# Last batch's layer-norm statistics: the variance-plus-epsilon step moved from the Pool engine to the Vector engine, with the mean read straight from the aggregated statistics

A Trainium2 kernel in raw Bass, reviewed for correctness before it was run.

## The reference

~~~python
import numpy as np
import jax
import jax.numpy as jnp
def _softmax(x, axis=-1):
    return jax.nn.softmax(x, axis=axis)
def _gelu(x):
    return jax.nn.gelu(x, approximate=True)
def _silu(x):
    return jax.nn.silu(x)
def _sigmoid(x):
    return jax.nn.sigmoid(x)
def _layernorm(x, axis=-1, eps=1e-05):
    m = jnp.mean(x, axis=axis, keepdims=True)
    v = jnp.var(x, axis=axis, keepdims=True)
    return (x - m) / jnp.sqrt(v + eps)
def _scatter_add(tgt, idx, src, axis=0):
    return tgt.at[idx].add(src)
def _segment_sum(src, seg, n):
    return jax.ops.segment_sum(src, seg, n)
kernel_name = 'mk_sandwich_d1_jaxref_r4_2e9ffb'
def setup_inputs(seed: int=0):
    np.random.seed(seed)
    _w = jnp.asarray
    def _L0_attn_setup():
        import math
        import jax, jax.numpy as jnp
        import numpy as np
        N_HEADS = 16
        D_EMBED = 256
        key = jax.random.key(seed)
        ks = jax.random.split(key, 5)
        b, l, d = (2, 512, D_EMBED)
        return {'x': jax.random.normal(ks[0], (b, l, d), dtype=jnp.float32), 'w_in': jax.random.normal(ks[1], (3 * d, d), dtype=jnp.float32) * 0.02, 'b_in': jax.random.normal(ks[2], (3 * d,), dtype=jnp.float32) * 0.02, 'w_out': jax.random.normal(ks[3], (d, d), dtype=jnp.float32) * 0.02, 'b_out': jax.random.normal(ks[4], (d,), dtype=jnp.float32) * 0.02}
    _L0_attn_in = _L0_attn_setup()
    def _L0_ffn_setup():
        import jax, jax.numpy as jnp
        import numpy as np
        B, S, D, F, E, R = (4, 512, 256, 1024, 8, 4)
        key = jax.random.key(seed)
        ks = jax.random.split(key, 8)
        s_in = 1.0 / np.sqrt(D)
        s_ff = 1.0 / np.sqrt(F)
        return {'hidden_states': jax.random.normal(ks[0], (B, S, D), jnp.float32), 'gate_W': jax.random.normal(ks[1], (E, D), jnp.float32) * s_in, 'gate_b': jnp.zeros((E,), jnp.float32), 'wi_W': jax.random.normal(ks[2], (F, D), jnp.float32) * s_in, 'wi_b': jnp.zeros((F,), jnp.float32), 'wo_W': jax.random.normal(ks[3], (D, F), jnp.float32) * s_ff, 'wo_b': jnp.zeros((D,), jnp.float32), 'lora_A': jax.random.normal(ks[4], (E, R, D), jnp.float32) * s_in, 'lora_B': jax.random.normal(ks[5], (E, F, R), jnp.float32) * 0.02}
    _L0_ffn_in = _L0_ffn_setup()
    _d = {'L0_attn_x': _L0_attn_in['x'], 'L0_attn_w_in': _L0_attn_in['w_in'], 'L0_attn_b_in': _L0_attn_in['b_in'], 'L0_attn_w_out': _L0_attn_in['w_out'], 'L0_attn_b_out': _L0_attn_in['b_out'], 'L0_ffn_gate_W': _L0_ffn_in['gate_W'], 'L0_ffn_gate_b': _L0_ffn_in['gate_b'], 'L0_ffn_wi_W': _L0_ffn_in['wi_W'], 'L0_ffn_wi_b': _L0_ffn_in['wi_b'], 'L0_ffn_wo_W': _L0_ffn_in['wo_W'], 'L0_ffn_wo_b': _L0_ffn_in['wo_b'], 'L0_ffn_lora_A': _L0_ffn_in['lora_A'], 'L0_ffn_lora_B': _L0_ffn_in['lora_B']}
    _x0 = _d['L0_attn_x']
    _d['L0_attn_x'] = jax.random.normal(jax.random.fold_in(jax.random.key(seed), 1), (8, 512, 256), dtype=_x0.dtype)
    del _x0
    return _d
def reference(L0_attn_x, L0_attn_w_in, L0_attn_b_in, L0_attn_w_out, L0_attn_b_out, L0_ffn_gate_W, L0_ffn_gate_b, L0_ffn_wi_W, L0_ffn_wi_b, L0_ffn_wo_W, L0_ffn_wo_b, L0_ffn_lora_A, L0_ffn_lora_B):
    def _L0_attn_ref(x, w_in, b_in, w_out, b_out):
        import math
        import jax, jax.numpy as jnp
        import numpy as np
        N_HEADS = 16
        D_EMBED = 256
        b, l, d = x.shape
        h = N_HEADS
        scale = 1.0 / math.sqrt(d // h)
        x_proj = (x @ w_in.T + b_in).reshape(b, l, h, -1)
        q, k, v = jnp.split(x_proj, 3, axis=-1)
        att = jnp.einsum('blhd,bmhd->blmh', q, k) * scale
        att = jax.nn.softmax(att, axis=2)
        opt = jnp.einsum('blmh,blhd->blhd', att, v).reshape(b, l, d)
        return opt @ w_out.T + b_out
    def _L0_ffn_ref(hidden_states, gate_W, gate_b, wi_W, wi_b, wo_W, wo_b, lora_A, lora_B):
        import jax, jax.numpy as jnp
        import numpy as np
        B, S, D, F, E, R = (4, 512, 256, 1024, 8, 4)
        x = hidden_states
        logits = jnp.einsum('bsd,ed->bse', x, gate_W) + gate_b
        top1 = jnp.argmax(jax.nn.softmax(logits, axis=-1), axis=-1)
        base = jnp.einsum('bsd,fd->bsf', x, wi_W) + wi_b
        out = jnp.zeros_like(x)
        for i in range(lora_A.shape[0]):
            lora = jnp.einsum('bsr,fr->bsf', jnp.einsum('bsd,rd->bsr', x, lora_A[i]), lora_B[i])
            inter = jax.nn.relu(base + lora)
            expert_out = jnp.einsum('bsf,df->bsd', inter, wo_W) + wo_b
            mask = (top1 == i).astype(x.dtype)[..., None]
            out = out + mask * expert_out
        return out
    x = L0_attn_x
    x = x + _layernorm(_L0_attn_ref(_layernorm(x, axis=-1), L0_attn_w_in, L0_attn_b_in, L0_attn_w_out, L0_attn_b_out), axis=-1)
    x = x + _layernorm(_L0_ffn_ref(_layernorm(x, axis=-1), L0_ffn_gate_W, L0_ffn_gate_b, L0_ffn_wi_W, L0_ffn_wi_b, L0_ffn_wo_W, L0_ffn_wo_b, L0_ffn_lora_A, L0_ffn_lora_B), axis=-1)
    return x
_drawn_inputs = setup_inputs
def setup_inputs(seed=0):
    import zlib
    import numpy as np
    out = dict(_drawn_inputs(seed))
    spreads = {'L0_ffn_gate_b': (0.0, 0.1), 'L0_ffn_wi_b': (0.0, 0.1), 'L0_ffn_wo_b': (0.0, 0.1)}
    factors = {}
    for name, (base, spread) in spreads.items():
        noise = np.random.default_rng([zlib.crc32(name.encode()), seed]).standard_normal(out[name].shape)
        drawn = base * np.exp(spread * noise) if base else spread * noise
        out[name] = jnp.asarray(drawn.astype(out[name].dtype))
    for name, factor in factors.items():
        out[name] = (out[name] * factor).astype(out[name].dtype)
    return out
~~~

## The kernel before

This version passed the check below.

Parts that the change does not touch are left out, as marked.

~~~python
from contextlib import ExitStack
import numpy as np
import concourse.bass as bass
from concourse import mybir
F32 = mybir.dt.float32
F32R = mybir.dt.float32r
ALU = mybir.AluOpType
ACT = mybir.ActivationFunctionType
AX_X = mybir.AxisListType.X
B, L, D, H, F, E, R = 8, 512, 256, 16, 1024, 8, 4
NT = L // 128
EPS = 1e-5
QK = (0, 2, 1, 3)
PIECES = 3
XB = 5
PAIRS = 32
IDLE, FULL = (25, 6, 4), (5, 20, 26, 31, 36, 38, 42, 46, 60, 68, 72, 75, 77, 81, 86, 87, 94, 95, 97, 100, 102, 103,
                           104, 105, 109, 110, 112, 116, 121, 126)
NS = 5
GATE_STEPS, MASK_STEPS = 10, 4
CONSTS, LATE = 11, 23
ALL, HALVES = (0, 1, 2, 3), ((0, 1), (2, 3))
def flat(ap):
    return ap.rearrange("p a b -> p (a b)")
def sandwich(nc, x, wqk, wv, bqk, wout, wgate, wi, lora, wib, wo, bfree, bg, ident, out):
    with ExitStack() as ctx:
        def sb(name, shape, dt=F32):
            return ctx.enter_context(nc.sbuf_tensor(name, shape, dt))
        def sem(name):
            return ctx.enter_context(nc.semaphore(name))
        ps = [ctx.enter_context(nc.psum_tensor(f"ps{i}", [128, 512], F32)) for i in range(NS)]
        pu = [ctx.enter_context(nc.psum_tensor(f"pu{i}", [128, 512], F32)) for i in range(8 - NS)]
# ... lines 33 to 56 left out
        ones_r = sb("ones_r", [128, 128], F32R)
        halves = sb("halves", [128, NT])
        w8 = sb("w8", [128, NT, E])
        nmax = sb("nmax", [128, 8])
# ... lines 61 to 63 left out
        st6 = [sb(f"st6_{i}", [128, NT, 6]) for i in range(3)]
        mv = [sb(f"mv_{i}", [128, NT, 2]) for i in range(3)]
        nmr = [sb(f"nmr_{i}", [128, 3, NT]) for i in range(3)]
        gs = sb("gs", [128, NT, 40])
        g8 = sb("g8", [128, 6, NT, E])
# ... lines 69 to 76 left out
        wo_st = xb[:, 2:4].rearrange("p x t d -> p (x t d)").rearrange("p (f d) -> p f d", f=8)
        lst = flat(y2[0:98])
        rl = flat(inter[0:1, 0, 0:2, :])
        gT = oT[0:80, 0, :]
        yT_last = xnT
        x_loaded = [sem(f"x_loaded{i}") for i in range(XB)]
        x0_loaded = [sem(f"x0_loaded{t}") for t in range(NT)]
        wqk_loaded, id_loaded, bqk_loaded, wv_loaded = sem("wqk_l"), sem("id_l"), sem("bqk_l"), sem("wv_l")
        bf_loaded, wo_loaded, wi_loaded, wg_loaded = sem("bf_l"), sem("wo_l"), sem("wi_l"), sem("wg_l")
        bg_loaded, wout_loaded, lora_loaded, lora_moved = sem("bg_l"), sem("wout_l"), sem("lora_l"), sem("lora_m")
        stacked = [sem(f"stacked{i}") for i in range(PIECES)]
        first_stacked = [[sem(f"first_stacked{c}_{p}") for p in range(2)] for c in range(2)]
        stored = [sem(f"stored{i}") for i in range(XB)]
        const_set, zeroed = sem("const_set"), sem("zeroed")
        qk_split, v_split, wqk_high = sem("qk_split"), sem("v_split"), sem("wqk_high")
        late = sem("late")
        scored, maxed, exped = sem("scored"), sem("maxed"), sem("exped")
        ratioed, scaled = sem("ratioed"), sem("scaled")
        xnT_ps, qk_ps, v_ps, oT_ps, y_ps, yT_ps = (sem(n + "_ps") for n in ("xnT", "qk", "v", "oT", "y", "yT"))
        gate_ps, gs_ps, lt_ps, f1_ps, f2_ps = (sem(n + "_ps") for n in ("gate", "gs", "lt", "f1", "f2"))
        xnT_high, qk_high, yT_high, f1_high = (sem(n + "_high") for n in ("xnT", "qk", "yT", "f1"))
        xnT_low, qk_low, yT_low, f1_low = (sem(n + "_low") for n in ("xnT", "qk", "yT", "f1"))
        f1_here, f1_pool_high, f1_pool_low = sem("f1_here"), sem("f1_pool_high"), sem("f1_pool_low")
        f1_last_high, f1_last_low = sem("f1_last_high"), sem("f1_last_low")
        v_here, oT_here, y_here, gT_here, lt_here, y2_here = (sem(n + "_here") for n in ("v", "oT", "y", "gT", "lt", "y2"))
        f2_tile_ps, y2_tile_here, tile_stored = sem("f2_tile_ps"), sem("y2_tile_here"), sem("tile_stored")
        stats = [sem(f"stats{i}") for i in range(4)]
        rstd = [sem(f"rstd{i}") for i in range(4)]
        normed = [sem(f"normed{i}") for i in range(4)]
        added = [None, sem("added1"), None, sem("added3")]
        v_whole, y2_whole = sem("v_whole"), sem("y2_whole")
        logits_here, gated, gate_exped, masked = (sem(n) for n in ("logits_here", "gated", "gate_exped", "masked"))
        bank_of, held, banks, filling = {}, {}, list(pu), set()
        def here(b):
            return 0 <= b < B
        def stage(b, i):
            buf = y2 if i % 2 else xn if b == B - 2 else y
            return flat(buf[:]).rearrange("p (f l) -> p f l", f=2)
        def place(g):
            b, n = divmod(g, PAIRS)
            if b < B - 1:
                return g // 8, n % 8 // 4, n % 4
            h, i, c, t = n // 16, n % 16 // 4, n % 4 // 2, n % 2
            return 4 * b + h + i, c, 2 * h + t
        def cols(h):
            return slice(256 * h, 256 * h + 256)
        def parts(bank):
            return bank[:].rearrange("p (c l) -> p c l", c=2)
        def pieces_at(piece):
            return 128 * (piece // PIECES + (piece % PIECES > 0))
        def first_piece(e, c, p):
            e.wait_ge(qk_low, 2 * c + 2)
            e.wait_ge(zeroed, PIECES)
            for t in range(4):
                qa, ka = t // 2, 2 + t % 2
                e.dma_start(stack[64 * p + t:64 * p + 64:4, 0, 1 - p:3:1 + p, c].bitcast(F32),
                            qk[p:128:8, qa:ka + 1:ka - qa, c].bitcast(F32)).then_inc(first_stacked[c][p], 16)
        def tensor(e):
            turn = [0]
# ... lines 136 to 145 left out
            def three(out_, lT, r, chunks, first, last):
                for n, c in enumerate(chunks):
                    for j, (a, b_) in enumerate(((0, 0), (0, 1), (1, 0))):
                        p = e.matmul(out_, lT(a, c), r(b_, c), start=first and n == 0 and j == 0,
                                     stop=last and n == len(chunks) - 1 and j == 2)
                return p
            def run_idle(bank, n):
# ... lines 153 to 157 left out
            def score(i):
# ... lines 159 to 162 left out
                if i in (0, 8):
                    e.wait_ge(first_stacked[c][0], 64)
                    e.wait_ge(first_stacked[c][1], 64)
                elif i % 16 == 0 or b_last(g) and i % 8 == 0:
                    e.wait_ge(stacked[piece % PIECES], pieces_at(piece))
                if i >= NS:
                    e.wait_ge(exped, i - NS + 1)
                if 4 <= i < 4 * PAIRS + 4 and i - 4 not in FULL:
                    run_idle(ps[i % NS], 1)
                st = stack[:, piece % PIECES]
                e.matmul(ps[i % NS][:], st[:, 1 - p, c, t * 128:(t + 1) * 128], st[:, 2, c, :], start=True,
                         stop=True).then_inc(scored, 1)
            def gates(out_, yt):
# ... lines 176 to 178 left out
                return e.matmul(out_[0:80], wg_r[:, 1, :], yt(0, 1), start=False, stop=True)
            def transposes(bank, src, c):
                for t in range(NT):
                    p = e.transpose(bank[:, t * 128:(t + 1) * 128], src[:, t, c * 128:(c + 1) * 128], id_s[:])
                return p
            def x_t(b, c):
# ... lines 185 to 195 left out
            def value(b, t):
                if here(b):
                    u, k = divmod(t, 2)
                    if k == 0:
                        filling.add(take(("v", b, u), v_here, 2 * b + u + 1))
                    o = bank_of["v", b, u][:, k * 256:(k + 1) * 256]
                    p = three(o, lambda a, c: xnT[:, a, c, t * 128:(t + 1) * 128], lambda a, c: wv_r[:, a, c, :],
# ... lines 203 to 211 left out
            def project(b, t):
                if here(b):
                    u, k = divmod(t, 2)
                    if b == 0 and t == 0:
                        e.wait_ge(wout_loaded, 16)
                    if k == 0:
                        filling.add(take(("y", b, u), y_here, 2 * b + u + 1))
                        e.wait_ge(oT_here, 2 * b + (u + 1 if b == B - 1 else 2))
                    o = bank_of["y", b, u][:, k * 256:(k + 1) * 256]
                    for c in range(2):
# ... lines 222 to 251 left out
            def f1(b, f):
                if here(b):
                    left = (f1_here, 6 * b + f + 1) if f < 6 else (f1_last_low, 2 * b + f - 5)
                    bank = banks[take(("f1", b, f), *left)]
                    three(bank[:], lambda a, c: wi_r[:, a, c, f * 128:(f + 1) * 128], lambda a, c: yT[:, a, c, :],
# ... lines 257 to 262 left out
            def f2(b, t, part):
                if here(b):
                    u, k = divmod(t, 2)
                    if k == 0 and part == 0:
                        filling.add(take(("f2", b, u), y2_here, 2 * b + u + 1))
                    o = bank_of["f2", b, u][:, k * 256:(k + 1) * 256]
                    if t == 0:
# ... lines 270 to 272 left out
                    p = three(o, lambda a, f: inter[:, a, f, t * 128:(t + 1) * 128], lambda a, f: wo_r[:, a, f, :],
                              range(4 * part, 4 * part + 4), part == 0, part == 1)
                    if part and k:
                        p.then_inc(f2_ps, 1)
                        filling.clear()
            def turn_half(name, src, b, h, left, there, wait):
                bank = banks[take((name, b, h), left, 2 * b + h + 1)]
                e.wait_ge(*wait)
                for c in range(2):
                    for t in HALVES[h]:
                        n = 256 * c + 128 * (t % 2)
                        p = e.transpose(bank[:, n:n + 128], src[:, t, c * 128:(c + 1) * 128], id_s[:])
                p.then_inc(there, 1)
            def o_half(h):
# ... lines 287 to 406 left out
        def scalar(e):
            def exponential(i):
# ... lines 409 to 411 left out
                h = 8 * c + 2 * (piece % 4) + p
                if b >= 2 and k == 0:
                    e.wait_ge(ratioed, 2 * (b - 2) + 2)
                e.wait_ge(maxed, i + 1)
# ... lines 416 to 421 left out
            def q_k(b, m):
                if here(b):
                    if m == QK[0] and b:
                        for piece in range(max(4 * b - 4, 1), 4 * b):
                            e.wait_ge(stacked[piece % PIECES], pieces_at(piece))
# ... lines 427 to 464 left out
            def f1(b, f):
                if here(b):
# ... lines 467 to 470 left out
                    if f == 4:
                        e.wait_ge(f1_pool_low, 3 * b + 1)
                    elif f == 2 and b:
                        e.wait_ge(added[3], 4 * b)
                    e.activation(stage(b, f // 2)[:, f % 2, :], bank_of["f1", b, f][:], ACT.Relu).then_inc(f1_here, 1)
# ... lines 476 to 494 left out
            def gate_exp_half(h):
                ts = slice(2 * h, 2 * h + 2)
                e.wait_ge(gated, GATE_STEPS * (B - 1 + h) + 2)
                e.activation(g8[:, 1, ts], g8[:, 0, ts], ACT.Exp).then_inc(gate_exped, 1)
# ... lines 499 to 506 left out
            def f2(b, u):
                if here(b):
                    e.wait_ge(f2_ps, 2 * b + u + 1)
                    if b and u == 0:
                        e.wait_ge(added[3], 4 * b)
                    e.activation(flat(y2[:, 2 * u:2 * u + 2, :]), bank_of["f2", b, u][:], ACT.Copy).then_inc(y2_here, 1)
# ... lines 513 to 573 left out
        def vector(e):
# ... lines 575 to 579 left out
            def low(to, bank, high, signal):
                e.tensor_tensor(to, bank[:], high.bitcast(F32), ALU.subtract).then_inc(signal, 1)
            def x_t(b, c):
                if here(b):
                    e.wait_ge(xnT_high, 2 * b + c + 1)
                    low(xnT[:, 1, c], bank_of["xnT", b, c], xnT[:, 0, c], xnT_low)
            def q_k(b, m):
                if here(b):
                    e.wait_ge(qk_high, 4 * b + QK.index(m) + 1)
                    e.scalar_tensor_tensor(qk[:, m // 2 * 2 + 1, m % 2], bank_of["qk", b, m][:], bqk_s[:, m:m + 1],
                                           qk[:, m // 2 * 2, m % 2].bitcast(F32), ALU.add,
                                           ALU.subtract).then_inc(qk_low, 1)
            def y_t(b, c):
                if here(b):
                    e.wait_ge(yT_high, 2 * b + c + 1)
                    low(yT[:, 1, c], bank_of["yT", b, c], yT[:, 0, c], yT_low)
            def y_half(h):
                b = B - 1
                e.wait_ge(yT_high, 2 * b + h + 1)
                e.tensor_tensor(yT_last[:, 1, :, cols(h)], parts(bank_of["yT", b, h]),
                                yT_last[:, 0, :, cols(h)].bitcast(F32), ALU.subtract).then_inc(yT_low, 1)
            def f1_last(b, f):
                if here(b):
                    e.wait_ge(f1_last_high, 2 * b + f - 5)
                    e.scalar_tensor_tensor(inter[:, 1, f, :], bank_of["f1", b, f][:], 0.0,
                                           inter[:, 0, f, :].bitcast(F32), ALU.max, ALU.subtract).then_inc(f1_last_low, 1)
            def f1_half(h, i):
                fs = slice(2 * i, 2 * i + 2)
                e.wait_ge(f1_high, 4 * h + i + 1)
                e.scalar_tensor_tensor(inter[:, 1, fs, cols(h)], parts(bank_of["f1", B - 1, h, i]), 0.0,
                                       inter[:, 0, fs, cols(h)].bitcast(F32), ALU.max, ALU.subtract).then_inc(f1_low, 1)
            def tile_stats(i, n, src, t):
                e.bn_stats(st6[n][:, t, :], src[:, t, :]).then_inc(stats[i], 1)
            def whole_stats(i, n, b, ts):
                e.wait_ge(stats[i], 8 * b + 2 * ts[0] + len(ts))
                for t in ts:
                    e.bn_aggr(mv[n][:, t, :], st6[n][:, t, :]).then_inc(stats[i], 1)
            def x_stats(b):
                if here(b):
                    e.wait_ge(x_loaded[b % XB], 16 * (b // XB + (b % XB > 0)))
                    if b:
                        e.wait_ge(normed[0], 4 * b)
                    for t in ALL:
                        tile_stats(0, 0, xb[:, b % XB], t)
                    whole_stats(0, 0, b, ALL)
            def project(b, u):
                if here(b):
                    e.wait_ge(y_ps, 2 * b + u + 1)
                    n = b - 1 if b < B - 1 else b - 2
                    if n >= 0:
                        e.wait_ge(f1_pool_low, 3 * n + 3)
                    if b == 0:
                        e.wait_ge(bf_loaded, 16)
                    e.tensor_tensor(y[:, 2 * u:2 * u + 2, :], parts(bank_of["y", b, u]),
                                    bf[:, 1, :].unsqueeze(1).to_broadcast([128, 2, D]), ALU.add).then_inc(y_here, 1)
            def y_stats(b, ts=ALL):
                if here(b):
                    for t in ts:
                        if t % 2 == 0:
                            e.wait_ge(y_here, 2 * b + t // 2 + 1)
                        tile_stats(1, 1, y, t)
                    whole_stats(1, 1, b, ts)
            def sum_stats(b, ts=ALL):
                if here(b):
                    for t in ts:
                        e.wait_ge(added[1], 4 * b + t + 1)
                        tile_stats(2, 1, xb[:, b % XB], t)
# ... lines 647 to 664 left out
            def ratio_half(h):
                b, ts = B - 1, slice(2 * h, 2 * h + 2)
                e.wait_ge(exped, 2 * PAIRS * b + PAIRS * (h + 1))
                e.wait_ge(scaled, 4 * b)
# ... lines 669 to 671 left out
            def wide(i, ts):
                return g1[:, i, ts].unsqueeze(2).to_broadcast([128, ts.stop - ts.start, E])
            def gate_1(b, h=0, ts=slice(0, NT)):
                if here(b):
                    n = GATE_STEPS * (b + h)
# ... lines 677 to 679 left out
                    e.wait_ge(gated, n + 1)
                    e.tensor_tensor(g8[:, 0, ts], lg, wide(0, ts), ALU.subtract).then_inc(gated, 1)
            def gate_2(b, h=0, ts=slice(0, NT)):
                if here(b):
                    n = GATE_STEPS * (b + h)
                    e.wait_ge(gate_exped, b + h + 1)
                    e.tensor_reduce(g1[:, 1, ts], g8[:, 1, ts], AX_X, ALU.add).then_inc(gated, 1)
                    e.wait_ge(gated, n + 3)
                    e.reciprocal(g1[:, 2, ts], g1[:, 1, ts]).then_inc(gated, 1)
                    e.wait_ge(gated, n + 4)
                    e.tensor_tensor(g8[:, 2, ts], g8[:, 1, ts], wide(2, ts), ALU.mult).then_inc(gated, 1)
                    e.wait_ge(gated, n + 5)
                    e.tensor_reduce(g1[:, 3, ts], g8[:, 2, ts], AX_X, ALU.max).then_inc(gated, 1)
                    e.wait_ge(gated, n + 6)
                    e.tensor_tensor(g8[:, 3, ts], g8[:, 2, ts], wide(3, ts), ALU.is_equal).then_inc(gated, 1)
            def gate_3(b, h=0, ts=slice(0, NT)):
                if here(b):
                    n = GATE_STEPS * (b + h)
                    e.wait_ge(gated, n + 7)
                    e.tensor_tensor(g8[:, 4, ts], g8[:, 3, ts], w8[:, ts], ALU.mult).then_inc(gated, 1)
                    e.wait_ge(gated, n + 8)
                    e.tensor_reduce(g1[:, 4, ts], g8[:, 4, ts], AX_X, ALU.max).then_inc(gated, 1)
                    e.wait_ge(gated, n + 9)
                    if b:
                        e.wait_ge(masked, MASK_STEPS * b)
                    e.tensor_tensor(g8[:, 5, ts], g8[:, 4, ts], wide(4, ts), ALU.is_equal).then_inc(gated, 1)
            def gate_half(step, h):
                (gate_1, gate_2, gate_3)[step - 1](B - 1, h, slice(2 * h, 2 * h + 2))
            def last_stats(t):
                if t == 0:
                    e.wait_ge(added[3], 4 * (B - 1))
                e.wait_ge(f2_tile_ps, t + 1)
                e.tensor_tensor(y2[:, t, :], bank_of["f2", B - 1, t][:, 0:256], bf[:, 2, :],
                                ALU.add).then_inc(y2_tile_here, 1)
                e.wait_ge(y2_tile_here, t + 1)
                tile_stats(3, 2, y2, t)
                whole_stats(3, 2, B - 1, (t,))
            def norm(i, n, dst, src, b, ts):
                e.wait_ge(rstd[i], (6 if i in (1, 2) else 3) * b + 3 + 3 * (ts[0] // len(ts)))
                for t in ts:
                    e.tensor_scalar(dst[:, t, :], src[:, t, :], nmr[n][:, 0, t:t + 1], nmr[n][:, 2, t:t + 1], ALU.add,
                                    ALU.mult).then_inc(normed[i], 1)
            def add(i, src, b, ts):
                e.wait_ge(normed[i], 4 * b + ts[-1] + 1)
                for t in ts:
                    e.tensor_tensor(xb[:, b % XB, t, :], xb[:, b % XB, t, :], src[:, t, :], ALU.add).then_inc(added[i], 1)
            for t in ALL:
                e.wait_ge(x0_loaded[t], 16)
                tile_stats(0, 0, xb[:, 0], t)
            whole_stats(0, 0, 0, ALL)
            e.wait_ge(stats[0], 8)
            e.tensor_scalar(nmr[0][:, 1, :], mv[0][:, :, 1], EPS, None, ALU.add).then_inc(rstd[0], 2)
            e.wait_ge(rstd[0], 3)
            for t in ALL:
                e.tensor_scalar(xn[:, t, :], xb[:, 0, t, :], mv[0][:, t, 0:1], nmr[0][:, 2, t:t + 1], ALU.subtract,
                                ALU.mult).then_inc(normed[0], 1)
            e.wait_ge(bqk_loaded, 16)
            e.tensor_scalar(bqk_s[:, 0:2], bqk_s[:, 0:2], 0.25, None, ALU.mult).then_inc(qk_split, 1)
            for i, (lo, hi, k) in enumerate(((0, 256, 0.25), (256, 512, 1.0))):
                e.wait_ge(wqk_high, i + 1)
                e.scalar_tensor_tensor(wqk_r[:, 1, :, lo:hi], wqk_st[:, :, lo:hi], k,
                                       wqk_r[:, 0, :, lo:hi].bitcast(F32), ALU.mult, ALU.subtract).then_inc(qk_split, 1)
            x_t(0, 0), x_t(0, 1)
            e.wait_ge(v_split, 1)
            e.tensor_tensor(wv_r[:, 1], wv_st, wv_r[:, 0].bitcast(F32), ALU.subtract).then_inc(v_split, 1)
            q_k(0, 0), q_k(0, 2), q_k(0, 1), q_k(0, 3)
            x_stats(1)
            maximum(0), maximum(1)
            def slot(s):
                maximum(2 * PAIRS * b + s + 2)
# ... lines 750 to 784 left out
            ratio(b - 1), ratio_whole(b - 1), slot(0), slot(1), slot(2), slot(3), f1_last(b - 2, 6), slot(4)
            slot(5), slot(6), slot(7), slot(8), f1_last(b - 2, 7), slot(9), project(b - 1, 0)
            y_stats(b - 1, HALVES[0]), slot(10), project(b - 1, 1), slot(11), slot(12), y_stats(b - 1, HALVES[1])
            slot(13), slot(14), slot(15), sum_stats(b - 1, HALVES[0]), slot(16), slot(17), slot(18), slot(19)
            slot(20), slot(21), sum_stats(b - 1, HALVES[1]), slot(22), slot(23), slot(24), slot(25), slot(26)
            slot(27), slot(28), slot(29), y_t(b - 1, 0), y_t(b - 1, 1), y2_stats(b - 2, HALVES[0]), slot(30)
            ratio_half(0), slot(31), slot(32), slot(33), slot(34), gate_1(b - 1), slot(35), gate_2(b - 1)
            gate_3(b - 1), slot(36), y2_stats(b - 2, HALVES[1]), slot(37), slot(38), slot(39), slot(40), slot(41)
            slot(42), slot(43), project(b, 0), slot(44), slot(45), y_stats(b, HALVES[0]), slot(46), slot(47)
            slot(48), slot(49), slot(50), slot(51), slot(52), sum_stats(b, HALVES[0]), slot(53), slot(54), slot(55)
            slot(56), slot(57), slot(58), slot(59), slot(60), slot(61), ratio_half(1), f1_last(b - 1, 6)
            f1_last(b - 1, 7), project(b, 1), y_stats(b, HALVES[1]), y_half(0), norm(1, 1, y, y, b, HALVES[1])
            add(1, y, b, HALVES[1]), sum_stats(b, HALVES[1]), gate_half(1, 0), gate_half(2, 0)
            norm(2, 1, y, xb[:, b % XB], b, HALVES[1]), gate_half(3, 0), y_half(1), gate_half(1, 1), gate_half(2, 1)
            gate_half(3, 1), f1_half(0, 0), f1_half(0, 1), f1_half(0, 2), f1_half(0, 3), y2_stats(b - 1, HALVES[0])
            y2_stats(b - 1, HALVES[1]), f1_half(1, 0), f1_half(1, 1), f1_half(1, 2), f1_half(1, 3), last_stats(0)
            last_stats(1), norm(3, 2, y2, y2, b, (0,)), norm(3, 2, y2, y2, b, (1,)), last_stats(2), last_stats(3)
            norm(3, 2, y2, y2, b, (2,)), add(3, y2, b, (0,)), add(3, y2, b, (1,)), add(3, y2, b, (2,))
            norm(3, 2, y2, y2, b, (3,)), add(3, y2, b, (3,))
        def pool(e):
            def spread(i, n, b, ts=ALL):
                s = slice(ts[0], ts[-1] + 1)
                k = (6 if i in (1, 2) else 3) * b + 3 * (ts[0] // len(ts))
                e.wait_ge(stats[i], 8 * b + 2 * ts[-1] + 2)
                e.tensor_scalar(nmr[n][:, 0, s], mv[n][:, s, 0], -1.0, None, ALU.mult).then_inc(rstd[i], 1)
                e.tensor_scalar(nmr[n][:, 1, s], mv[n][:, s, 1], EPS, None, ALU.add).then_inc(rstd[i], 1)
                e.wait_ge(rstd[i], k + 2)
                e.tensor_tensor(nmr[n][:, 2, s], nmr[n][:, 1, s], halves[:, s], ALU.pow).then_inc(rstd[i], 1)
                return k + 3
            def norm(i, n, dst, src, b, ts=ALL):
                e.wait_ge(rstd[i], spread(i, n, b, ts))
                for t in ts:
                    e.tensor_scalar(dst[:, t, :], src[:, t, :], nmr[n][:, 0, t:t + 1], nmr[n][:, 2, t:t + 1], ALU.add,
                                    ALU.mult).then_inc(normed[i], 1)
            def add(i, src, b, ts=ALL):
                e.wait_ge(normed[i], 4 * b + ts[-1] + 1)
                for t in ts:
                    e.tensor_tensor(xb[:, b % XB, t, :], xb[:, b % XB, t, :], src[:, t, :], ALU.add).then_inc(added[i], 1)
            def mask(b, h=0, ts=slice(0, NT)):
                if here(b):
                    n, nt = MASK_STEPS * (b + h), ts.stop - ts.start
                    mlf = ml[:, ts].rearrange("p t e r -> p t (e r)")
                    e.wait_ge(gated, GATE_STEPS * (b + h) + GATE_STEPS)
                    e.tensor_tensor(ml[:, ts], gs[:, ts, 8:40].rearrange("p t (e r) -> p t e r", e=E),
                                    g8[:, 5, ts].unsqueeze(3).to_broadcast([128, nt, E, R]), ALU.mult).then_inc(masked, 1)
                    e.wait_ge(masked, n + 1)
                    e.tensor_copy(mh[:, ts], mlf).then_inc(masked, 1)
                    if b:
                        e.wait_ge(lt_ps, b)
                    e.wait_ge(masked, n + 2)
                    e.tensor_copy(ms[:, ts, 0:64].rearrange("p t (k r) -> p t k r", k=2),
                                  mh[:, ts].bitcast(F32).unsqueeze(2).to_broadcast([128, nt, 2, 32])).then_inc(masked, 1)
                    e.tensor_tensor(ms[:, ts, 64:96], mlf, mh[:, ts].bitcast(F32), ALU.subtract).then_inc(masked, 1)
            def mask_half(h):
                mask(B - 1, h, slice(2 * h, 2 * h + 2))
            def x_norm(b):
                if here(b):
                    if b:
                        e.wait_ge(xnT_ps, 2 * b)
# ... lines 844 to 859 left out
            def v_bias(b):
                e.wait_ge(v_here, 2 * b + 2)
                for t in ALL:
                    e.tensor_tensor(vo[:, b % 2, t, :], vo[:, b % 2, t, :], bf[:, 0, :], ALU.add).then_inc(v_whole, 1)
            def y2_bias(b, u):
                if here(b):
                    e.wait_ge(y2_here, 2 * b + u + 1)
                    for t in HALVES[u]:
                        e.tensor_tensor(y2[:, t, :], y2[:, t, :], bf[:, 2, :], ALU.add).then_inc(y2_whole, 1)
            def f1_lows(b, part, i):
                if here(b):
# ... lines 871 to 875 left out
                    e.tensor_tensor(inter[:, 1, f:f + 2, :], whole, high.bitcast(F32),
                                    ALU.subtract).then_inc(f1_pool_low, 1)
            def y_norm(b, ts):
                if here(b):
                    norm(1, 1, y, y, b, ts), add(1, y, b, ts)
            def sum_norm(b, ts):
                if here(b):
                    norm(2, 1, y, xb[:, b % XB], b, ts)
            def y2_norm(b):
                if here(b):
                    norm(3, 2, y2, y2, b), add(3, y2, b)
            def half(i):
                return slice(512 * i, 512 * i + 512)
            def late_halves(n, parts, loaded, value):
                e.wait_ge(loaded, value)
                for to, whole in parts:
                    e.tensor_copy(to[:, 0], whole).then_inc(late, 1)
                for i, (to, whole) in enumerate(parts):
                    e.wait_ge(late, n + i + 1)
                    e.tensor_tensor(to[:, 1], whole, to[:, 0].bitcast(F32), ALU.subtract).then_inc(late, 1)
            e.memset(ones_r[:].bitcast(F32), 1.0).then_inc(const_set, 1)
            e.memset(halves[:], -0.5).then_inc(const_set, 1)
            for i in range(E):
                e.memset(w8[:, :, i:i + 1], float(E - i)).then_inc(const_set, 1)
# ... lines 900 to 902 left out
            e.wait_ge(const_set, CONSTS)
            e.wait_ge(rstd[0], 2)
            e.tensor_tensor(nmr[0][:, 2, :], nmr[0][:, 1, :], halves[:], ALU.pow).then_inc(rstd[0], 1)
            e.wait_ge(normed[0], 4)
            first_piece(e, 0, 1)
# ... lines 908 to 912 left out
            late_halves(16, [(wg_r[:].rearrange("p c (a m) -> p a c m", a=2), wg_s[:])], wg_loaded, 16)
            e.wait_ge(lora_loaded, 32)
            e.wait_ge(late, 18)
            for i in range(2):
                e.tensor_copy(lb_r[:, half(i)], lst[:, half(i)]).then_inc(late, 1)
            e.wait_ge(late, 20)
            e.tensor_tensor(rl, lst[96:97], lb_r[96:97].bitcast(F32), ALU.subtract).then_inc(late, 1)
            e.wait_ge(late, 21)
            e.tensor_tensor(lb_r[32:64], lst[32:64], lb_r[32:64].bitcast(F32), ALU.subtract).then_inc(late, 1)
            e.wait_ge(id_loaded, 16)
            e.wait_ge(late, 22)
            e.tensor_tensor(fold[:], id_s[0:80, 0:40], id_s[0:80, 40:80], ALU.add).then_inc(late, 1)
            e.wait_ge(late, LATE)
            e.wait_ge(bf_loaded, 16)
            v_bias(0)
            b = 1
            scale(b - 1), x_norm(b + 1), v_bias(b), y_norm(b - 1, HALVES[0]), y_norm(b - 1, HALVES[1])
            sum_norm(b - 1, HALVES[0]), sum_norm(b - 1, HALVES[1]), mask(b - 1), f1_lows(b - 1, 0, 0)
            f1_lows(b - 1, 0, 1)
            for b in range(2, B - 1):
                scale(b - 1), f1_lows(b - 2, 1, 0), x_norm(b + 1), y_norm(b - 1, HALVES[0])
                y_norm(b - 1, HALVES[1]), sum_norm(b - 1, HALVES[0]), sum_norm(b - 1, HALVES[1]), y2_bias(b - 2, 0)
                v_bias(b), y2_bias(b - 2, 1), mask(b - 1), y2_norm(b - 2), f1_lows(b - 1, 0, 0)
                f1_lows(b - 1, 0, 1)
            b = B - 1
            scale(b - 1), f1_lows(b - 2, 1, 0), y_norm(b - 1, HALVES[0]), y_norm(b - 1, HALVES[1])
            sum_norm(b - 1, HALVES[0]), sum_norm(b - 1, HALVES[1]), y2_bias(b - 2, 0), v_bias(b), scale_half(0)
            y2_bias(b - 2, 1), mask(b - 1), y2_norm(b - 2), y_norm(b, HALVES[0]), f1_lows(b - 1, 0, 0)
            f1_lows(b - 1, 0, 1), f1_lows(b - 1, 1, 0), scale_half(1), sum_norm(b, HALVES[0])
            spread(1, 1, b, HALVES[1]), spread(2, 1, b, HALVES[1]), y2_bias(b - 1, 0), mask_half(0), mask_half(1)
            y2_bias(b - 1, 1), y2_norm(b - 1), spread(3, 2, b, (0,)), spread(3, 2, b, (1,)), spread(3, 2, b, (2,))
            spread(3, 2, b, (3,))
        def sync(e):
            def load_x(b):
                if here(b):
                    if b >= XB:
                        e.wait_ge(stored[b % XB], 16 * (b // XB))
                    e.dma_start(xb[:, b % XB], x[b].rearrange("(t p) d -> p t d", p=128)).then_inc(x_loaded[b % XB], 16)
            def stacks(b, j):
                if here(b):
                    piece = 4 * b + j
                    ring = piece % PIECES
                    e.wait_ge(qk_low, 4 * b + 4)
                    if j >= PIECES and b == B - 1:
                        e.wait_ge(scored, 2 * PAIRS * b + (8 if j == PIECES else 40))
                    elif piece >= PIECES:
                        e.wait_ge(scored, 16 * (piece - PIECES) + 16)
                    for p in range(2):
                        for t in range(4):
                            qa, ka, s = t // 2, 2 + t % 2, 2 * (j % 4) + p
                            dst = stack[64 * p + t:64 * p + 64:4, ring, 1 - p:3:1 + p].rearrange(
                                "p q c l -> p q (c l)")
                            src = qk[s:128:8, qa:ka + 1:ka - qa].rearrange("p q c l -> p q (c l)")
                            e.dma_start(dst.bitcast(F32), src.bitcast(F32)).then_inc(stacked[ring], 16)
            def store(b):
                if here(b):
                    e.wait_ge(added[3], 4 * b + 4)
                    e.dma_start(out[b].rearrange("(t p) d -> p t d", p=128), xb[:, b % XB]).then_inc(stored[b % XB], 16)
            for t in ALL:
                e.dma_start(xb[:, 0, t], x[0, t * 128:(t + 1) * 128, :]).then_inc(x0_loaded[t], 16)
            e.wait_ge(wqk_loaded, 16)
# ... lines 974 to 1027 left out
def kernel(L0_attn_x, L0_attn_w_in, L0_attn_b_in, L0_attn_w_out, L0_attn_b_out, L0_ffn_gate_W, L0_ffn_gate_b,
# ... lines 1029 to 1052 left out
    biases = np.stack([bv, arr(L0_attn_b_out), arr(L0_ffn_wo_b)])
    bfree = np.broadcast_to(biases[None], (128, 3, D))
    bg = np.concatenate([arr(L0_ffn_gate_b), np.zeros(40 + E * R, np.float32)])[:, None]
    ins = {"x": arr(L0_attn_x), "wqk": wqk, "wv": wv, "bqk": bqk, "wout": wout, "wgate": wgate, "wi": wi,
           "lora": lora, "wib": wib, "wo": wo, "bfree": bfree, "bg": bg, "ident": np.eye(128, dtype=np.float32)}
    nc = bacc.Bacc("TRN2", target_bir_lowering=False, num_devices=1)
    arrays, aps = {}, []
    for name, a in ins.items():
        a = np.ascontiguousarray(a)
        arrays["in_" + name] = a
        aps.append(nc.dram_tensor("in_" + name, a.shape, mybir.dt.from_np(a.dtype), kind="ExternalInput").ap())
    aps.append(nc.dram_tensor("out_y", (B, L, D), F32, kind="ExternalOutput").ap())
# ... lines 1065 to 1068 left out
~~~

## The change

In the last batch the tail of the kernel waits on short statistic chains that cross from Vector to Pool and back. Pool used to issue three small instructions per chain: negate the mean, add epsilon to the variance, and raise the result to -0.5. Vector now adds epsilon itself right after `bn_aggr` and signals `widened[i]`, so Pool issues only the `pow` in `power` and raises `rstd[i]` by three to keep the existing wait values. Vector's `norm` subtracts `mv[n][:, t, 0:1]`, so the negated mean is no longer needed there.

~~~diff
--- before.py
+++ after.py
@@ -102,8 +102,9 @@
         f2_tile_ps, y2_tile_here, tile_stored = sem("f2_tile_ps"), sem("y2_tile_here"), sem("tile_stored")
         stats = [sem(f"stats{i}") for i in range(4)]
         rstd = [sem(f"rstd{i}") for i in range(4)]
         normed = [sem(f"normed{i}") for i in range(4)]
+        widened = [None] + [sem(f"widened{i}") for i in range(1, 4)]
         added = [None, sem("added1"), None, sem("added3")]
         v_whole, y2_whole = sem("v_whole"), sem("y2_whole")
         logits_here, gated, gate_exped, masked = (sem(n) for n in ("logits_here", "gated", "gate_exped", "masked"))
         bank_of, held, banks, filling = {}, {}, list(pu), set()
@@ -613,8 +614,12 @@
             def whole_stats(i, n, b, ts):
                 e.wait_ge(stats[i], 8 * b + 2 * ts[0] + len(ts))
                 for t in ts:
                     e.bn_aggr(mv[n][:, t, :], st6[n][:, t, :]).then_inc(stats[i], 1)
+                if b == B - 1 and (i == 3 or i in (1, 2) and ts == HALVES[1]):
+                    s = slice(ts[0], ts[-1] + 1)
+                    e.wait_ge(stats[i], 8 * b + 2 * ts[-1] + 2)
+                    e.tensor_scalar(nmr[n][:, 1, s], mv[n][:, s, 1], EPS, None, ALU.add).then_inc(widened[i], 1)
             def x_stats(b):
                 if here(b):
                     e.wait_ge(x_loaded[b % XB], 16 * (b // XB + (b % XB > 0)))
                     if b:
@@ -716,9 +721,9 @@
                 whole_stats(3, 2, B - 1, (t,))
             def norm(i, n, dst, src, b, ts):
                 e.wait_ge(rstd[i], (6 if i in (1, 2) else 3) * b + 3 + 3 * (ts[0] // len(ts)))
                 for t in ts:
-                    e.tensor_scalar(dst[:, t, :], src[:, t, :], nmr[n][:, 0, t:t + 1], nmr[n][:, 2, t:t + 1], ALU.add,
+                    e.tensor_scalar(dst[:, t, :], src[:, t, :], mv[n][:, t, 0:1], nmr[n][:, 2, t:t + 1], ALU.subtract,
                                     ALU.mult).then_inc(normed[i], 1)
             def add(i, src, b, ts):
                 e.wait_ge(normed[i], 4 * b + ts[-1] + 1)
                 for t in ts:
@@ -810,8 +815,12 @@
                 e.tensor_scalar(nmr[n][:, 1, s], mv[n][:, s, 1], EPS, None, ALU.add).then_inc(rstd[i], 1)
                 e.wait_ge(rstd[i], k + 2)
                 e.tensor_tensor(nmr[n][:, 2, s], nmr[n][:, 1, s], halves[:, s], ALU.pow).then_inc(rstd[i], 1)
                 return k + 3
+            def power(i, n, b, ts):
+                s = slice(ts[0], ts[-1] + 1)
+                e.wait_ge(widened[i], ts[0] + 1 if i == 3 else 1)
+                e.tensor_tensor(nmr[n][:, 2, s], nmr[n][:, 1, s], halves[:, s], ALU.pow).then_inc(rstd[i], 3)
             def norm(i, n, dst, src, b, ts=ALL):
                 e.wait_ge(rstd[i], spread(i, n, b, ts))
                 for t in ts:
                     e.tensor_scalar(dst[:, t, :], src[:, t, :], nmr[n][:, 0, t:t + 1], nmr[n][:, 2, t:t + 1], ALU.add,
@@ -938,11 +947,11 @@
             scale(b - 1), f1_lows(b - 2, 1, 0), y_norm(b - 1, HALVES[0]), y_norm(b - 1, HALVES[1])
             sum_norm(b - 1, HALVES[0]), sum_norm(b - 1, HALVES[1]), y2_bias(b - 2, 0), v_bias(b), scale_half(0)
             y2_bias(b - 2, 1), mask(b - 1), y2_norm(b - 2), y_norm(b, HALVES[0]), f1_lows(b - 1, 0, 0)
             f1_lows(b - 1, 0, 1), f1_lows(b - 1, 1, 0), scale_half(1), sum_norm(b, HALVES[0])
-            spread(1, 1, b, HALVES[1]), spread(2, 1, b, HALVES[1]), y2_bias(b - 1, 0), mask_half(0), mask_half(1)
-            y2_bias(b - 1, 1), y2_norm(b - 1), spread(3, 2, b, (0,)), spread(3, 2, b, (1,)), spread(3, 2, b, (2,))
-            spread(3, 2, b, (3,))
+            power(1, 1, b, HALVES[1]), power(2, 1, b, HALVES[1]), y2_bias(b - 1, 0), mask_half(0), mask_half(1)
+            y2_bias(b - 1, 1), y2_norm(b - 1), power(3, 2, b, (0,)), power(3, 2, b, (1,)), power(3, 2, b, (2,))
+            power(3, 2, b, (3,))
         def sync(e):
             def load_x(b):
                 if here(b):
                     if b >= XB:
~~~

## The check

The check is the build for the chip, then a run in the instruction-level simulator with its race detector on. The run must end, and the outputs must be finite and agree with the reference within bounds. The ways it can end:

A. it passes
B. a data race: two accesses to the same memory (SBUF, PSUM or DRAM) that nothing orders, a PSUM bank conflict among them
C. a semaphore race: a wait that different increments can meet, or an increment or clear that is not ordered with a wait and can change what the wait sees
D. deadlock or hang: instructions wait on each other for ever, whether the build finds the cycle, the simulator stops, or the run times out
E. NaN or inf turns up in an output or on the way
F. wrong values: finite, but they differ from the reference by more than the check allows
G. a read of memory that was never written or still holds another tile's data, or an access out of bounds
H. the build refuses the kernel: no space, an operand or instruction that the hardware rules do not allow, or a check of the builder such as low-precision accumulation
I. the chip stops the program with an error

## The review, before the run

**Scope.** Vector's visible `norm` calls are all in the last trip, b = 7: (1, HALVES[1]), (2, HALVES[1]) and four single tiles for i = 3. Pool's lists already cover every other y, sum and y2 norm, so the new `mv` operand does not reach earlier batches. The new block is guarded by `b == B - 1` and either i = 3 or `ts == HALVES[1]`. It fires once each for i = 1 and i = 2, and four times for i = 3. The visible `y2_stats` calls stop at b = 6.

**stats counts.** Each batch adds 8.
- For i = 1 and 2 at HALVES[1], the two `bn_aggr` bring the count to 64. The new wait is 56 + 6 + 2 = 64.
- For i = 3, tile t, the wait is 56 + 2t + 2, the value its own `bn_aggr` reaches.
- So `mv` has landed before the new `tensor_scalar` reads it and before `norm` reads the mean.

**rstd counts.**
- For i = 1 and 2, seven batches give 42, Pool's HALVES[0] `spread` gives 45 and `power` gives 48. `norm` waits 42 + 3 + 3 = 48.
- For i = 3, seven batches give 21, then 24 + 3t after each `power`. `norm` waits 21 + 3 + 3t.
- Only Pool increments these three semaphores. No visible wait falls inside a jump of three. A step above one was already in use on `rstd[0]`.

**widened counts.** `widened[1]` and `widened[2]` reach 1 and are waited at 1. `widened[3]` reaches t + 1 and is waited at `ts[0] + 1`. Vector is the only producer.

**nmr[1] and mv[1], shared by i = 1 and i = 2.** This place deserves the least trust, because Vector now writes row 1 of a buffer that only Pool wrote for n = 1.
- First write, i = 1: the last Pool users of columns 2:4 are `sum_norm(6, HALVES[1])`. Vector has already run `y_t(6, …)`, which waits on `yT_high`. That comes from the transposes of y, which need `normed[2]`. Pool's `pow` and norms for that half therefore precede it. The old `bn_aggr` into `mv[1]` relied on the same chain.
- Concurrent Pool work on HALVES[0] touches columns 0:2 only, so the bytes are disjoint.
- Second write, i = 2: Pool's `power(1)` reads row 1. Vector's `norm(1)` waited for `rstd[1]` at 48 before `sum_stats` starts.
- `power(2)` overwrites row 2, which `norm(1)` reads. Vector's `add` waits `normed[1]` at 32 before the work leading to `widened[2]`, so those reads are finished.
- `bn_aggr` for i = 2 overwrites the means that `norm(1)` now reads. The same `normed[1]` wait closes this hazard.

**nmr[2] and mv[2].** `last_stats(0)` waits `added[3]` at 28, so Pool's `y2_norm(6)` is complete, including its reads of all three rows. Later tiles use separate columns.

**Deadlock.** `power` stands where `spread` stood in Pool's list. `widened[1]` is signalled before `y_half(0)`, and `sum_norm(b, HALVES[0])`, which that step ultimately needs, precedes `power(1)` on Pool. `widened[3]` for tiles 0 and 1 precedes their norms, and the same holds for tiles 2 and 3. No new cycle appears.

**Dropped Pool waits.** `power` no longer waits on `stats[i]`. `widened[i]` is raised by a Vector instruction behind a wait on that same value, so it implies at least as much.

**Operands.** The two pointer scalars are both float32 at partition 0, as the Trainium skill's VectorE page requires for equal dtypes. The opening x norm already uses the same `ALU.subtract, ALU.mult` pair with `mv` and `nmr`. Shapes are [128, 2] or [128, 1] on both sides. Row 0 of `nmr` is left unwritten for these tiles and no visible code reads it for them.

**Numerics.** x − mean equals x + (−mean). Epsilon and the power are unchanged.

**Resources.** The visible semaphores total about one hundred with the three new ones, under the 256 on the core, of which some are reserved.

Chances: A 94%, B 2.5%, C 1%, D 1%, E 0.2%, F 0.6%, G 0.2%, H 0.4%, I 0.1%.
Forecast: A.

## The result

The version passed the check.

## An earlier try

An earlier version of this change failed with a semaphore race:

~~~text
SemaphoreRace: DVE (I-7037) waits for semaphore $184 rstd3 >= 24, which can be met by Pool (I-7903) (incremented it to 24) and also by DVE (I-7035) (incremented it to 26): on hardware the wait may pass after either.
~~~

From that version to this one:

~~~diff
--- before.py
+++ after.py
@@ -97,18 +97,19 @@
         xnT_high, qk_high, yT_high, f1_high = (sem(n + "_high") for n in ("xnT", "qk", "yT", "f1"))
         xnT_low, qk_low, yT_low, f1_low = (sem(n + "_low") for n in ("xnT", "qk", "yT", "f1"))
         f1_here, f1_pool_high, f1_pool_low = sem("f1_here"), sem("f1_pool_high"), sem("f1_pool_low")
         f1_last_high, f1_last_low = sem("f1_last_high"), sem("f1_last_low")
         v_here, oT_here, y_here, gT_here, lt_here, y2_here = (sem(n + "_here") for n in ("v", "oT", "y", "gT", "lt", "y2"))
         f2_tile_ps, y2_tile_here, tile_stored = sem("f2_tile_ps"), sem("y2_tile_here"), sem("tile_stored")
         stats = [sem(f"stats{i}") for i in range(4)]
         rstd = [sem(f"rstd{i}") for i in range(4)]
         normed = [sem(f"normed{i}") for i in range(4)]
+        widened = [None] + [sem(f"widened{i}") for i in range(1, 4)]
         added = [None, sem("added1"), None, sem("added3")]
         v_whole, y2_whole = sem("v_whole"), sem("y2_whole")
         logits_here, gated, gate_exped, masked = (sem(n) for n in ("logits_here", "gated", "gate_exped", "masked"))
         bank_of, held, banks, filling = {}, {}, list(pu), set()
         def here(b):
             return 0 <= b < B
         def stage(b, i):
             buf = y2 if i % 2 else xn if b == B - 2 else y
             return flat(buf[:]).rearrange("p (f l) -> p f l", f=2)
@@ -611,19 +612,19 @@
             def tile_stats(i, n, src, t):
                 e.bn_stats(st6[n][:, t, :], src[:, t, :]).then_inc(stats[i], 1)
             def whole_stats(i, n, b, ts):
                 e.wait_ge(stats[i], 8 * b + 2 * ts[0] + len(ts))
                 for t in ts:
                     e.bn_aggr(mv[n][:, t, :], st6[n][:, t, :]).then_inc(stats[i], 1)
                 if b == B - 1 and (i == 3 or i in (1, 2) and ts == HALVES[1]):
                     s = slice(ts[0], ts[-1] + 1)
                     e.wait_ge(stats[i], 8 * b + 2 * ts[-1] + 2)
-                    e.tensor_scalar(nmr[n][:, 1, s], mv[n][:, s, 1], EPS, None, ALU.add).then_inc(rstd[i], 2)
+                    e.tensor_scalar(nmr[n][:, 1, s], mv[n][:, s, 1], EPS, None, ALU.add).then_inc(widened[i], 1)
             def x_stats(b):
                 if here(b):
                     e.wait_ge(x_loaded[b % XB], 16 * (b // XB + (b % XB > 0)))
                     if b:
                         e.wait_ge(normed[0], 4 * b)
                     for t in ALL:
                         tile_stats(0, 0, xb[:, b % XB], t)
                     whole_stats(0, 0, b, ALL)
             def project(b, u):
@@ -811,20 +812,20 @@
                 k = (6 if i in (1, 2) else 3) * b + 3 * (ts[0] // len(ts))
                 e.wait_ge(stats[i], 8 * b + 2 * ts[-1] + 2)
                 e.tensor_scalar(nmr[n][:, 0, s], mv[n][:, s, 0], -1.0, None, ALU.mult).then_inc(rstd[i], 1)
                 e.tensor_scalar(nmr[n][:, 1, s], mv[n][:, s, 1], EPS, None, ALU.add).then_inc(rstd[i], 1)
                 e.wait_ge(rstd[i], k + 2)
                 e.tensor_tensor(nmr[n][:, 2, s], nmr[n][:, 1, s], halves[:, s], ALU.pow).then_inc(rstd[i], 1)
                 return k + 3
             def power(i, n, b, ts):
                 s = slice(ts[0], ts[-1] + 1)
-                e.wait_ge(rstd[i], (6 if i in (1, 2) else 3) * b + 3 * (ts[0] // len(ts)) + 2)
-                e.tensor_tensor(nmr[n][:, 2, s], nmr[n][:, 1, s], halves[:, s], ALU.pow).then_inc(rstd[i], 1)
+                e.wait_ge(widened[i], ts[0] + 1 if i == 3 else 1)
+                e.tensor_tensor(nmr[n][:, 2, s], nmr[n][:, 1, s], halves[:, s], ALU.pow).then_inc(rstd[i], 3)
             def norm(i, n, dst, src, b, ts=ALL):
                 e.wait_ge(rstd[i], spread(i, n, b, ts))
                 for t in ts:
                     e.tensor_scalar(dst[:, t, :], src[:, t, :], nmr[n][:, 0, t:t + 1], nmr[n][:, 2, t:t + 1], ALU.add,
                                     ALU.mult).then_inc(normed[i], 1)
             def add(i, src, b, ts=ALL):
                 e.wait_ge(normed[i], 4 * b + ts[-1] + 1)
                 for t in ts:
                     e.tensor_tensor(xb[:, b % XB, t, :], xb[:, b % XB, t, :], src[:, t, :], ALU.add).then_inc(added[i], 1)
~~~

## Which parts matter

Each of these was run through the same check:

- the change without its part at lines 617 to 617 (from `def x_stats(b):`) of the kernel before: deadlocked ("DeadlockException: Deadlock detected! / simulate(): machine quiescent with 54 timeline(s) still parked — deadlock: /   core 0 I-3355: parked on DeviceAcquire { device: Engine { engine: PE, component: WAIT_STAGE }, role: OTHER, parts: DeviceParts { mask: 65535, mode: 0 } }")

## Why

**One engine per semaphore.** An earlier try let Vector raise `rstd[i]` by 2 and Pool by 1. It failed on "rstd3 >= 24".
- That value is the first tile's `norm`: 3·7 + 3 + 0 = 24.
- Vector runs `last_stats(0)` and `last_stats(1)` before that `norm`, and in that version each raised `rstd[3]` by 2.
- In the reported order Pool brought the count to 24 and Vector then brought it to 26.
- Another order needs no Pool step at all: 21 + 2 + 2 = 25 already meets 24. `norm` could then read row 2 of `nmr[2]` before the `pow` had written it.

In the passing version the moved Vector step raises `widened[i]`, and in the printed code Pool alone raises `rstd[1]` to `rstd[3]`. Pool's two `power` steps for the first tiles give 24 and then 27, in Pool's own order, so 24 means the first `pow` is done.

**The step of three.** The wait in Vector's `norm` kept its values.
- For i = 1 and 2 the count is 42 after seven batches and 45 after Pool's first half; `.then_inc(rstd[i], 3)` makes it 48, which `norm` awaits.
- A step of 1 would leave 46, and `norm` could not pass. That slip was not run.

**The widening block is the only source of `widened`.** Without the block placed before `def x_stats(b):`, the kernel deadlocked.
- On Pool, `power(1, 1, b, HALVES[1])` comes after `sum_norm(b, HALVES[0])` and waits for `widened[1]` at 1, which nothing raises.
- On Vector, `y_stats(b, HALVES[1])` and `y_half(0)` come first. Then `norm(1, 1, y, y, b, HALVES[1])` waits for `rstd[1]` at 48, which only that stuck `power` would give.
- So Vector waits for Pool, and Pool waits for a signal that no longer exists.

The printed message shows one parked PE instruction and is cut short, so the link to that instruction is not shown.

With the block in place, `widened[1]` is raised inside `y_stats(b, HALVES[1])`, ahead of the `norm` that depends on it.

**The statistics are complete before they are used.** The block waits `8 * b + 2 * ts[-1] + 2`. For tiles 2 and 3 this is 56 + 6 + 2 = 64, which is the count after both `bn_aggr`. For i = 3, tile t, it is 56 + 2t + 2, reached by that tile's own `bn_aggr`. Pool's `widened` wait therefore covers the `stats` wait that `power` omits.

**Shared buffers, i = 1 and i = 2.** Both use `mv[1]` and `nmr[1]`.
- The second write of row 1 comes after `norm(1)` has seen 48, so `power(1)` has finished reading.
- `add(1, y, b, HALVES[1])` waits for `normed[1]` at 32 before `sum_stats(b, HALVES[1])` starts. The reads of the mean and of row 2 by `norm(1)` are then finished.
- The first write of row 1 must follow Pool's `sum_norm(b - 1, HALVES[1])`. Vector's `sum_stats(b, HALVES[0])` waits for `added[1]` at 29 and 30. Pool raises these in `y_norm(b, HALVES[0])`, which it issues later than that `sum_norm`.

**The mean operand.** `power` writes only row 2, so row 0 of `nmr` is stale for these tiles. Keeping the old operand in Vector's `norm` would have used an earlier batch's mean; this was not run. `mv[n][:, t, 0:1]` with `ALU.subtract` gives the same arithmetic, and the opening norm already uses that form.

**Not settled.** The two failing runs decide the semaphore split and the need for the block. The step of three, the mean operand and the buffer reuse rest on the passing run and on the counts above.

## On a chip

The pass does not show whether the tail gets shorter on a chip, nor whether `bn_aggr` and `pow` there give the simulator's values; nothing shown measures either. The handoffs between Vector and Pool rest on the code: each signal sits on the producing instruction, and the PSUM page of the Trainium skill states that such updates fire when the instruction completes.

## The review in hindsight

The forecast was right. The deciding step was "Only Pool increments these three semaphores", together with "Vector is the only producer" for `widened`. The earlier try failed exactly where that property was missing. The deadlock step, "`widened[1]` is signalled before `y_half(0)`", also names a signal that matters: the run without the block, in which nothing raises it, deadlocked.

One argument was weaker than it had to be. For the first write of row 1 the review relied on "the transposes of y, which need `normed[2]`", but the wait in front of those transposes is left out. A chain in printed code does the same work: `sum_stats(b, HALVES[0])` waits on `added[1]` for values that Pool raises after `sum_norm(b - 1, HALVES[1])`.

The review did not work out what a shared semaphore would have cost. Adding two Vector steps of 2 to 21 gives 25, past the awaited 24, and shows why the separate semaphore matters.

## What to carry to other kernels

When one step of a chain moves to another engine, be wary of letting both engines raise the old counting semaphore. Add up the increments that one engine can make alone while running ahead by a tile, and see whether the sum reaches a wait meant for the other engine. Here a separate semaphore for the moved step removed the ambiguity; the remaining producer then had to raise the old one by the full amount that the kept waits expect. Check also that the new signal has a source on every path that waits for it, since here leaving out that source deadlocked the kernel.
